# A change to a kernel

A Trainium2 kernel in raw Bass. Each change is traced through the code before it is run; then its result is given, and at the end why.

## The inputs

From the reference program:

~~~python
kernel_name = 'mk_macaron_d1_jaxref_r4_230e6f'
~~~

The reference program's inputs, by name, type and shape:

~~~text
L0_attn_X: float32 [1, 4096, 256]
L0_attn_Wq: float32 [256, 256]
L0_attn_Wk: float32 [256, 256]
L0_attn_Wv: float32 [256, 256]
L0_attn_Wo: float32 [256, 256]
L0_attn_We: float32 [32, 256]
L0_ffn_w_gate: float32 [704, 256]
L0_ffn_w_up: float32 [704, 256]
L0_ffn_w_down: float32 [256, 704]
~~~

## The kernel

This version passes the check below. Parts that the changes do not touch are left out, as marked.

~~~python
from contextlib import ExitStack, contextmanager
import numpy as np
import concourse.bass as bass
from concourse import mybir
F32 = mybir.dt.float32
F32R = mybir.dt.float32r
I32 = mybir.dt.int32
ALU = mybir.AluOpType
ACT = mybir.ActivationFunctionType
AX = mybir.AxisListType
P = 128
T = 4096
TT = T // P
D = 256
KD = D // P
H = 16
DK = D // H
DE = D // 8
I = 704
HI = I // 2
IP = 768
KI = IP // P
BLK = 16
QB = 512
NQB = T // QB
KT = T // P
QT = QB // P
KB = T // 512
STEPS = H * NQB
# ... lines 30 to 34 left out
        self.eng, self.sem, self.base, self.n = eng, sem, 0, 0
# ... lines 36 to 71 left out
        self.src, self.nb, self.xn, self.step = src, nb, xn, step
# ... lines 73 to 77 left out
        chain.step(dve.tensor_reduce(q.amax, blocks_of(q.src), AX.X, ALU.max, apply_absolute_value=True))
# ... lines 79 to 93 left out
    last = []
# ... lines 95 to 98 left out
def quant_back(pool, chain, q, dst, free=None):
# ... lines 100 to 108 left out
def weights_phase(nc, sem, weights, ident, sel, x_all, x_in, stats, out_w, dram, w_saved):
    wg, wu, wd, wq, wk, wv, wo, we = weights
    with ExitStack() as ctx:
        sb = lambda name, shape, dt=F32: ctx.enter_context(nc.sbuf_tensor(name, shape, dt))
# ... lines 113 to 125 left out
        ps = [ctx.enter_context(nc.psum_tensor(f"w_ps{n}", [P, 2, 512], F32)) for n in range(4)]
# ... lines 127 to 244 left out
def ffn_phase(nc, sem, tag, x_all, norm, ident, reload, w, out, w_saved):
    stats, mean, var, tmp, rstd, root = norm
    with ExitStack() as ctx:
        sb = lambda name, shape, dt=F32: ctx.enter_context(nc.sbuf_tensor(name + tag, shape, dt))
# ... lines 249 to 281 left out
        with nc.Block() as block:
# ... lines 283 to 418 left out
            def _(pe):
# ... lines 420 to 436 left out
                def turn_h(t):
# ... lines 438 to 440 left out
                    for k in range(KI):
                        last = pe.transpose(ht_ps[:, k // 3, (k % 3) * P:(k % 3 + 1) * P], hq[:, k * P:(k + 1) * P], ident[:, :])
                    last.then_inc(ht_ready, 1)
                def down(t):
# ... lines 445 to 447 left out
                    for k in range(KI):
                        last = three_products(pe, y_ps[:, 0:D], ht_hi[:, k, :], ht_lo[:, k, :], w["d_hi"][:, k, :], w["d_lo"][:, k, :],
# ... lines 450 to 467 left out
def projection_phase(nc, sem, x_all, norm, ident, w, v_all, scratch):
    stats, mean, var, tmp, rstd, root = norm
    with ExitStack() as ctx:
        sb = lambda name, shape, dt=F32: ctx.enter_context(nc.sbuf_tensor(name, shape, dt))
# ... lines 472 to 474 left out
        xt_ps = ctx.enter_context(nc.psum_tensor("p_xt_ps", [P, KD, QB], F32))
        out_ps = ctx.enter_context(nc.psum_tensor("p_out_ps", [P, 6, 512], F32))
        chain, var_ready, root_ready, rstd_ready = sem("p_chain"), sem("p_var_ready"), sem("p_root_ready"), sem("p_rstd_ready")
        xh_ready, xt_ready, xhi_ready, xlo_ready = sem("p_xh_ready"), sem("p_xt_ready"), sem("p_xhi_ready"), sem("p_xlo_ready")
        out_ready, hi_ready, lo_ready, v_copied = sem("p_out_ready"), sem("p_hi_ready"), sem("p_lo_ready"), sem("p_v_copied")
# ... lines 480 to 487 left out
        with nc.Block() as block:
            @block.sync
            def _(sp):
                def body(b, n):
                    cols = slice(b * QB, (b + 1) * QB) if isinstance(b, int) else bass.ds(b * QB, QB)
                    for slot in range(NS):
                        sp.wait_ge(hi_ready, NS * b + slot + 1)
                        sp.wait_ge(lo_ready, NS * b + slot + 1)
                        hi, lo = s_hi[n][:, slot, :].bitcast(F32), s_lo[n][:, slot, :].bitcast(F32)
                        if slot < 4:
                            name, rows = "qk"[slot // 2], slice(slot % 2 * P, (slot % 2 + 1) * P)
                            sp.dma_start(scratch[name + "_hi"][rows, cols], hi).then_inc(saved[n], 16)
                            sp.dma_start(scratch[name + "_lo"][rows, cols], lo).then_inc(saved[n], 16)
                        else:
                            dst, parts = (scratch["c_key"], (hi, lo, hi)) if slot == 4 else (scratch["c_query"], (hi, hi, lo))
                            for i, part in enumerate(parts):
                                sp.dma_start(dst[i * DE:(i + 1) * DE, cols], part[0:DE, :]).then_inc(saved[n], 16)
# ... lines 505 to 508 left out
            def _(dve):
                link = Chain(dve, chain)
                norm_scales(dve, link, norm, var_ready, root_ready).then_inc(rstd_ready, 1)
                dve.wait_ge(rstd_ready, 1)
                def x_norm(b):
                    if not is_first(b):
                        dve.wait_ge(xt_ready, b)
                    for j in range(QT):
                        t = b * QT + j
                        last = dve.tensor_scalar(xh[:, j, :], x_all[:, t, :], mean[:, bass.ds(t, 1)], rstd[:, bass.ds(t, 1)],
                                                 ALU.subtract, ALU.mult)
                    last.then_inc(xh_ready, 1)
                def x_lo(b, n):
                    dve.wait_ge(xhi_ready, b + 1)
                    dve.tensor_tensor(xt_lo[n][:, :, :], xt_ps[:, :, :], xt_hi[n][:, :, :].bitcast(F32), ALU.subtract).then_inc(xlo_ready, 1)
                def body(b, n):
                    if not isinstance(b, int) or b >= 2:
                        dve.wait_ge(saved[n], 8 * SAVES * (b - n))
                    for i, (bank, scale, slot) in enumerate(SPLITS):
                        if i == NEXT_AFTER - 1 and has_next(b):
                            x_norm(b + 1)
                        if i == NEXT_AFTER and has_next(b):
                            x_lo(b + 1, 1 - n)
                        dve.wait_ge(hi_ready, NS * b + i + 1)
                        dve.scalar_tensor_tensor(out=s_lo[n][:, slot, :], in0=out_ps[:, bank, :], scalar=scale, in1=s_hi[n][:, slot, :].bitcast(F32),
                                                 op0=ALU.mult, op1=ALU.subtract).then_inc(lo_ready, 1)
# ... lines 535 to 538 left out
            def _(act):
                act.wait_ge(var_ready, 1)
                act.activation(root, var, ACT.Sqrt).then_inc(root_ready, 1)
                def x_hi(b, n):
                    act.wait_ge(xt_ready, b + 1)
                    if not isinstance(b, int) or b >= 2:
                        act.wait_ge(out_ready, NP * (b - 1))
                    act.activation(xt_hi[n][:, :, :], xt_ps[:, :, :], ACT.Copy).then_inc(xhi_ready, 1)
                def body(b, n):
                    if not isinstance(b, int) or b >= 2:
                        act.wait_ge(saved[n], 8 * SAVES * (b - n))
                    for i, (bank, scale, slot) in enumerate(SPLITS):
                        if i == NEXT_AFTER and has_next(b):
                            x_hi(b + 1, 1 - n)
                        act.wait_ge(out_ready, NP * b + bank + 1)
                        if slot == 5:
                            act.wait_ge(lo_ready, NS * b + 5)
                        act.activation(s_hi[n][:, slot, :], out_ps[:, bank, :], ACT.Copy, scale=scale).then_inc(hi_ready, 1)
                    for v, bank in enumerate(V_BANKS):
                        act.wait_ge(out_ready, NP * b + len(PROD) + 1 + v)
                        for i in range(2):
                            last = act.activation(v_all[:, :, b * QT + 2 * v + i, :],
                                                  out_ps[:, bank, i * D:(i + 1) * D].rearrange("p (h i) -> p h i", h=H), ACT.Copy)
                        last.then_inc(v_copied, 1)
                x_hi(0, 0)
                in_pairs(act, NQB, body)
            @block.tensor
            def _(pe):
                def turn(b):
# ... lines 568 to 570 left out
                    for k in range(KD):
                        for j in range(QT):
                            last = pe.transpose(xt_ps[:, k, j * P:(j + 1) * P], xh[:, j, k * P:(k + 1) * P], ident[:, :])
                    last.then_inc(xt_ready, 1)
                def body(b, n):
                    pe.wait_ge(xlo_ready, b + 1)
                    for name, col, bank in PROD:
                        if bank == NEXT_AFTER and has_next(b):
                            turn(b + 1)
                        if not is_first(b):
                            pe.wait_ge(lo_ready, NS * (b - 1) + SPLIT_BY[bank])
                            if bank == V_BANKS[1]:
                                pe.wait_ge(v_copied, 2 * b)
                        cols = slice(col, col + P)
                        for k in range(KD):
                            last = three_products(pe, out_ps[:, bank, :], w[name + "_hi"][:, k, cols], w[name + "_lo"][:, k, cols],
                                                  xt_hi[n][:, k, :], xt_lo[n][:, k, :], k == 0, k == KD - 1)
                        last.then_inc(out_ready, 1)
                    for v, bank in enumerate(V_BANKS):
                        if v == 1:
                            pe.wait_ge(lo_ready, NS * b + SPLIT_BY[bank])
                        for i in range(2):
                            tok = slice((2 * v + i) * P, (2 * v + i + 1) * P)
                            for k in range(KD):
                                last = three_products(pe, out_ps[:, bank, i * D:(i + 1) * D], xt_hi[n][:, k, tok], xt_lo[n][:, k, tok],
                                                      w["v_hi"][:, k, :], w["v_lo"][:, k, :], k == 0, k == KD - 1)
# ... lines 597 to 659 stand in the diff
                link = Chain(pool, filled)
                for n in range(2):
# ... lines 662 to 668 stand in the diff
                    link(pool.memset(vh[n][:, :, DK:DK + 1], 1.0))
                def load_v(n, head):
                    pool.tensor_copy(vh[n][:, :, 0:DK], v_all[:, head, :, :]).then_inc(v_ready, 1)
                load_v(0, 0)
                load_v(1, 1)
                with pool.Fori(0, H // 2 - 1) as hp:
                    for n in range(2):
                        pool.wait_ge(pv_done, V_LEAD + NG * NQB * (2 * hp + n + 1))
# ... lines 677 to 714 stand in the diff
                    for j in range(QT):
                        sp.dma_start(scratch["attended"][bass.ds(s // NQB * DK, DK), bass.ds(s % NQB * QB + j * P, P)],
                                     result[n][32 * j:32 * j + DK, :]).then_inc(stored[n], 16)
                    sp.dma_start(scratch["sums"][bass.ds(s // NQB, 1), bass.ds(s % NQB * QB, QB)].rearrange("h (j t) -> (h j) t", j=QT),
                                 result[n][DK:P:32, :]).then_inc(stored[n], 16)
                for n in range(2):
                    sp.sem_inc(stored[n], R_LEAD)
                with sp.Fori(0, H // 2) as hp:
                    for kp in range(2):
# ... lines 724 to 729 stand in the diff
                                    store(s - 1, 1)
# ... lines 731 to 838 stand in the diff
                def take_sums(s):
                    act.wait_ge(pv_done, V_LEAD + NG * (s + 1))
                    act.wait_ge(fin_ready, F_LEAD + s)
                    act.activation(ot[:, :], o_ps[:, :], ACT.Copy).then_inc(ot_ready, 1)
                def take_result(s, n, earlier):
                    act.wait_ge(fin_ready, F_LEAD + s + 1)
                    act.wait_ge(stored[n], R_LEAD + STORES * earlier)
                    act.activation(result[n][:, :], o_fin, ACT.Copy).then_inc(result_ready, 1)
# ... lines 847 to 866 stand in the diff
                                with act.If(unless_first):
                                    take_result(s - 1, 1 - half, u + half - 1)
                steps(act, body)
                take_sums(STEPS - 1)
# ... lines 871 to 898 stand in the diff
    with ExitStack() as ctx:
        sb = lambda name, shape, dt=F32: ctx.enter_context(nc.sbuf_tensor(name, shape, dt))
        sums, inv = sb("o_sums", [P, QB]), sb("o_inv", [P, QB])
        at, scale, at_hi, at_lo = [[sb(f"o_{part}{n}", [P, KD, QB], dt) for n in range(2)]
                                   for part, dt in [("at", F32), ("scale", F32), ("at_hi", F32R), ("at_lo", F32R)]]
        y_ps = [ctx.enter_context(nc.psum_tensor(f"o_y_ps{n}", [P, QT, D], F32)) for n in range(2)]
        reload, sums_loaded, inv_ready, inv_saved = sem("o_reload"), sem("o_sums_loaded"), sem("o_inv_ready"), sem("o_inv_saved")
        loaded, at_ready, ahi_ready, alo_ready = [sem(f"o_loaded{n}") for n in range(2)], sem("o_at_ready"), sem("o_ahi_ready"), sem("o_alo_ready")
        y_ready, x_done, stats_done = sem("o_y_ready"), sem("o_x_done"), sem("o_stats_done")
        LOADS = 16 * KD * 2
        tiled = lambda rows: rows.rearrange("h (c t) -> (h c) t", t=QB)
        with nc.Block() as block:
            @block.sync
            def _(sp):
                sp.dma_start(sums[:, :], tiled(scratch["sums"])).then_inc(sums_loaded, 16)
                for name in w_dram:
                    sp.dma_start(w[name][:, :, :].bitcast(F32), w_dram[name]).then_inc(reload, 16)
                def load_values(b, n):
                    tok = slice(b * QB, (b + 1) * QB) if isinstance(b, int) else bass.ds(b * QB, QB)
                    for k in range(KD):
                        sp.dma_start(at[n][:, k, :], scratch["attended"][k * P:(k + 1) * P, tok]).then_inc(loaded[n], 16)
                def load_scales(b, n):
                    tok = slice(b * QB, (b + 1) * QB) if isinstance(b, int) else bass.ds(b * QB, QB)
                    heads = P // DK
                    for k in range(KD):
                        src = scratch["inv_sums"][k * heads:(k + 1) * heads, tok].unsqueeze(1).to_broadcast([heads, DK, QB])
                        sp.dma_start(scale[n][:, k, :], src).then_inc(loaded[n], 16)
                def body(b, n):
                    if has_next(b):
                        if not is_first(b):
                            sp.wait_ge(alo_ready, b)
                        load_values(b + 1, 1 - n)
                        load_scales(b + 1, 1 - n)
                load_values(0, 0)
                sp.wait_ge(inv_ready, 1)
                sp.dma_start(tiled(scratch["inv_sums"]), inv[:, :]).then_inc(inv_saved, 16)
                sp.wait_ge(inv_saved, 16)
                load_scales(0, 0)
                in_pairs(sp, NQB, body)
# ... lines 938 to 940 left out
            def _(act):
                def at_top(b, n):
                    act.wait_ge(at_ready, b + 1)
                    if not isinstance(b, int) or b >= 2:
                        act.wait_ge(y_ready, b - 1)
                    act.activation(at_hi[n][:, :, :], at[n][:, :, :], ACT.Copy).then_inc(ahi_ready, 1)
                in_pairs(act, NQB, at_top)
            @block.tensor
            def _(pe):
                pe.wait_ge(reload, 16 * len(w_dram))
                def body(b, n):
                    pe.wait_ge(alo_ready, b + 1)
                    if not isinstance(b, int) or b >= 2:
                        pe.wait_ge(x_done, b - 1)
                    for j in range(QT):
                        tok = slice(j * P, (j + 1) * P)
                        for k in range(KD):
                            last = three_products(pe, y_ps[n][:, j, :], at_hi[n][:, k, tok], at_lo[n][:, k, tok], w["o_hi"][:, k, :], w["o_lo"][:, k, :],
                                                  k == 0, k == KD - 1)
                    last.then_inc(y_ready, 1)
                in_pairs(pe, NQB, body)
            @block.vector
            def _(dve):
                def divide(b, n):
                    dve.wait_ge(loaded[n], LOADS * (b // 2 + 1) if isinstance(b, int) else LOADS // 2 * (b - n) + LOADS)
                    dve.tensor_tensor(at[n][:, :, :], at[n][:, :, :], scale[n][:, :, :], ALU.mult).then_inc(at_ready, 1)
                def split(b, n):
                    dve.wait_ge(ahi_ready, b + 1)
                    dve.tensor_tensor(at_lo[n][:, :, :], at[n][:, :, :], at_hi[n][:, :, :].bitcast(F32), ALU.subtract).then_inc(alo_ready, 1)
                def body(b, n):
                    if has_next(b):
                        divide(b + 1, 1 - n)
                    dve.wait_ge(y_ready, b + 1)
                    xb = x_all[:, b * QT:(b + 1) * QT, :] if isinstance(b, int) else x_all[:, bass.ds(b * QT, QT), :]
                    dve.tensor_tensor(xb, y_ps[n][:, :, :], xb, ALU.add).then_inc(x_done, 1)
                    if has_next(b):
                        split(b + 1, 1 - n)
                    dve.wait_ge(x_done, b + 1)
                    for j in range(QT):
                        dve.bn_stats(stats[:, b * QT + j, :], x_all[:, b * QT + j, :]).then_inc(stats_done, 1)
# ... lines 981 to 984 left out
                in_pairs(dve, NQB, body)
                dve.wait_ge(stats_done, TT)
def macaron_kernel(nc, x, wq, wk, wv, wo, we, w_gate, w_up, w_down, out):
    with ExitStack() as ctx:
        sem = lambda name: ctx.enter_context(nc.semaphore(name))
        def sbufs(stack, shapes):
            return {name: stack.enter_context(nc.sbuf_tensor(name, shape, dt)) for name, (shape, dt) in shapes.items()}
        FFN_W = {"gu_hi": ([P, KD, 2 * I], F32R), "gu_lo": ([P, KD, 2 * I], F32R), "d_hi": ([P, KI, D], F32R), "d_lo": ([P, KI, D], F32R)}
        OUT_W = {"o_hi": ([P, KD, D], F32R), "o_lo": ([P, KD, D], F32R)}
        ATTN_W = {f"{n}_{part}": ([P, KD, P if n == "e" else D], F32R) for n in "qkve" for part in ("hi", "lo")}
        dram = {name: nc.dram_tensor("saved_" + name, shape, F32, kind="Internal").ap() for name, (shape, dt) in {**FFN_W, **OUT_W}.items()}
        scratch = {name: nc.dram_tensor("scratch_" + name, [rows, T], F32, kind="Internal").ap()
                   for name, rows in [("q_hi", D), ("q_lo", D), ("k_hi", D), ("k_lo", D), ("c_key", 3 * DE), ("c_query", 3 * DE),
                                      ("attended", D), ("sums", H), ("inv_sums", H)]}
        keep = sbufs(ctx, {"x_all": ([P, TT, D], F32), "ident": ([P, P], F32), "sel": ([P, 32], F32), "stats": ([P, TT, 6], F32),
                           "mean": ([P, TT], F32), "var": ([P, TT], F32), "tmp": ([P, TT], F32), "rstd": ([P, TT], F32), "root": ([P, TT], F32)})
        x_all, ident, sel = keep["x_all"], keep["ident"], keep["sel"]
        norm = (keep["stats"], *(keep[n][:, :] for n in ("mean", "var", "tmp", "rstd", "root")))
        w_saved, ffn_reload = sem("w_saved"), sem("ffn_reload")
        with ExitStack() as values:
            v_all = values.enter_context(nc.sbuf_tensor("v_all", [P, H, TT, DK], F32))
            with ExitStack() as attn_w:
                w = sbufs(attn_w, ATTN_W)
                with ExitStack() as ffn_w:
                    wf, wo_split = sbufs(ffn_w, FFN_W), sbufs(ffn_w, OUT_W)
                    weights_phase(nc, sem, (w_gate, w_up, w_down, wq, wk, wv, wo, we), ident, sel, x_all, x, keep["stats"],
# ... lines 1011 to 1017 stand in the diff
            output_phase(nc, sem, x_all, norm, {n: dram[n] for n in OUT_W}, {n: wo_2[n + "_2"] for n in OUT_W}, scratch,
                         {n: dram[n] for n in FFN_W}, {n: wf_2[n + "_2"] for n in FFN_W}, ffn_reload)
            ffn_phase(nc, sem, "_2", x_all, norm, ident, (ffn_reload, 16 * len(FFN_W)), {n: wf_2[n + "_2"] for n in FFN_W}, out, None)
INS = ["L0_attn_X", "L0_attn_Wq", "L0_attn_Wk", "L0_attn_Wv", "L0_attn_Wo", "L0_attn_We", "L0_ffn_w_gate", "L0_ffn_w_up", "L0_ffn_w_down"]
def kernel(**inputs):
    import concourse.bacc as bacc
    from concourse.bass_utils import run_bass_kernel_spmd
    nc = bacc.Bacc("TRN2", target_bir_lowering=False, num_devices=1)
    arrays, args = {}, []
    for name in INS:
        a = np.ascontiguousarray(inputs[name])
        arrays[f"in_{name}"] = a
        args.append(nc.dram_tensor(f"in_{name}", a.shape, mybir.dt.from_np(a.dtype), kind="ExternalInput").ap())
    args.append(nc.dram_tensor("out_x", (1, T, D), F32, kind="ExternalOutput").ap())
    macaron_kernel(nc, *args)
    return run_bass_kernel_spmd(nc, [arrays], core_ids=[0]).results[0]["out_x"]
~~~

## The check

Each version is built for the chip and then run in the instruction-level simulator with its race detector on. The run must end, and the outputs must be finite and agree with the reference within bounds. A version can fail by a data race, a semaphore race, a deadlock, NaN or inf, wrong values, a read of memory that it has not written, or a refusal by the build. The simulator fills memory that was never written with NaN and refuses most reads of bytes that still belong to an earlier tile. The race detector takes semaphore waits and drains, with what follows from them, as order. Queue order serves between TensorE's matmuls and transposes, except in the row-tile case below; on another engine it does not order a compute instruction's write after an earlier compute instruction's read, whatever the distance. It also counts as data races, when nothing orders them, two engines on one PSUM bank and 32-partition quadrant, reads included; two matmuls from different row tiles of one tiling mode into one bank and quadrant; and two Pool instructions in which different Q7 cores both read or both write the same 16 partitions, the cores being counted from each operand's start partition. A wait on an engine's compute instruction covers its earlier compute instructions. Most reads of SBUF or PSUM bytes last written under another tensor's name are refused, padding included.

## Change 1, to the kernel above

~~~diff
--- before.py
+++ after.py
@@ -597,63 +597,62 @@
                         last.then_inc(out_ready, 1)
                 turn(0)
                 in_pairs(pe, NQB, body)
-FINE = 4
-COARSE = 2
-RING = 8
-GROUP = 4
-NG = KT // GROUP
-TURN_AT = 28
-FINISH_AT = 10
-RESULT_AT = 13
-def attention_phase(nc, sem, sel, ident, v_all, scratch):
+COARSE = 3
+RING = 4
+GROUP = 2
+PAIRS = KT // 2
+NG = PAIRS // GROUP
+UNITS = QT * KB
+AHEAD = 8
+FINISH_AFTER = 15
+SUMS_AFTER = 1
+RESULT_AFTER = 2
+HALF = P // 2
+M_ROW = 2 * DK
+def attention_phase(nc, sem, sel, v_all, scratch):
     with ExitStack() as ctx:
         sb = lambda name, shape, dt=F32: ctx.enter_context(nc.sbuf_tensor(name, shape, dt))
-        key_a, key_b = [sb(f"key_a{n}", [P, T], F32R) for n in range(2)], [sb(f"key_b{n}", [P, T], F32R) for n in range(2)]
-        query_a, query_b = [sb(f"query_a{n}", [P, QB], F32R) for n in range(2)], [sb(f"query_b{n}", [P, QB], F32R) for n in range(2)]
+        key_a, key_b = [sb(f"key_a{n}", [P, T // 2], F32R) for n in range(2)], [sb(f"key_b{n}", [P, T // 2], F32R) for n in range(2)]
+        key_c = sb("key_c", [P, T // 2], F32R)
+        query_a, query_b, query_c = [[sb(f"query_{part}{n}", [P, QB], F32R) for n in range(2)] for part in "abc"]
         max_query = [sb(f"max_query{n}", [P, QB], F32R) for n in range(2)]
         vh = [sb(f"vh{n}", [P, KT, 32]) for n in range(2)]
-        probs = sb("probs", [P, RING, QB])
+        probs = sb("probs", [P, RING, 2, QB])
         ot = sb("ot", [P, QB])
-        tops = sb("tops", [P, QT, KB])
-        neg_max = sb("neg_max", [P, QT])
-        max_hi = sb("max_hi", [P, QT], F32R)
-        max_parts = sb("max_parts", [P, QT, 2])
+        tops = [sb(f"tops{n}", [P, QT, KB]) for n in range(2)]
+        neg_max = [sb(f"neg_max{n}", [P, QT], F32R) for n in range(2)]
         result = [sb(f"result{n}", [P, P]) for n in range(2)]
-        fine = [ctx.enter_context(nc.psum_tensor(f"fine{n}", [P, QB], F32)) for n in range(FINE)]
+        fine = [ctx.enter_context(nc.psum_tensor(f"fine{n}", [P, 2, QB], F32)) for n in range(2)]
         coarse = [ctx.enter_context(nc.psum_tensor(f"coarse{n}", [P, 512], F32)) for n in range(COARSE)]
         o_ps = ctx.enter_context(nc.psum_tensor("o_ps", [P, QB], F32))
-        misc = ctx.enter_context(nc.psum_tensor("misc", [P, 512], F32))
-        first_banks = coarse + fine
-        o_fin = misc[:, 0:P]
-        m_ps = coarse[0][0:2, :]
-        M_ROWS = slice(32, 34)
+        o_fin = coarse[(FINISH_AFTER + 1) % COARSE][:, 0:P]
+        half_rows = lambda r, first, count: slice(r * HALF + first, r * HALF + first + count)
         filled, v_filled = sem("filled"), sem("v_filled")
-        c_loaded = [sem(f"c_loaded{n}") for n in range(2)]
+        c_loaded = sem("c_loaded")
         k_loaded, kb_loaded = [[sem(f"{name}_loaded{n}") for n in range(2)] for name in ("k", "kb")]
         q_loaded = [sem(f"q_loaded{n}") for n in range(2)]
-        mq_loaded = [sem(f"mq_loaded{n}") for n in range(2)]
+        mq_loaded, m_loaded = [[sem(f"{name}_loaded{n}") for n in range(2)] for name in ("mq", "m")]
         v_ready = sem("v_ready")
         fine_ready, probs_ready, pv_done = sem("fine_ready"), sem("probs_ready"), sem("pv_done")
-        coarse_ready, tops_ready, neg_ready, hi_ready, parts_ready, m_turned, m_ready = (
-            sem("coarse_ready"), sem("tops_ready"), sem("neg_ready"), sem("hi_ready"), sem("parts_ready"), sem("m_turned"), sem("m_ready"))
+        coarse_ready, tops_ready, neg_ready = sem("coarse_ready"), sem("tops_ready"), sem("neg_ready")
         ot_ready, fin_ready, result_ready = sem("ot_ready"), sem("fin_ready"), sem("result_ready")
         stored = [sem(f"stored{n}") for n in range(2)]
-        P_LEAD, V_LEAD, F_LEAD, N_LEAD, O_LEAD = FINE, RING // GROUP, 1, 1, 1
+        P_LEAD, V_LEAD, F_LEAD, N_LEAD, O_LEAD = 2, RING // GROUP, 1, 1, 1
         STORES = 16 * (QT + 1)
         R_LEAD = 2 * STORES
-        K_DMAS, KB_DMAS, Q_DMAS, MQ_DMAS = 32, 16, 64, 48
+        C_DMAS, K_DMAS, KB_DMAS, Q_DMAS, MQ_DMAS, M_DMAS = 16 * 6, 16 * 4, 16 * 2, 16 * 10, 16 * 6, 16 * 2 * QT
         def steps(eng, body):
             pairs = NQB // 2
             with eng.Fori(0, H // 2) as hp:
                 for kp in range(2):
                     u = (hp * 2 + kp) * pairs
-                    body(hp, u, 0, kp, last_keys=1 - kp, unless_first=hp if kp == 0 else None, next_head=False)
-                    body(hp, u, 1, kp, last_keys=kp, unless_first=None, next_head=False)
+                    body(hp, u, 0, kp, last_keys=1 - kp, unless_first=hp if kp == 0 else None, ends=NQB)
+                    body(hp, u, 1, kp, last_keys=kp, unless_first=None, ends=NQB - 1)
                     with eng.Fori(1, pairs - 1) as i:
-                        body(hp, u + i, 0, kp, last_keys=kp, unless_first=None, next_head=False)
-                        body(hp, u + i, 1, kp, last_keys=kp, unless_first=None, next_head=False)
-                    body(hp, u + pairs - 1, 0, kp, last_keys=kp, unless_first=None, next_head=False)
-                    body(hp, u + pairs - 1, 1, kp, last_keys=kp, unless_first=None, next_head=True)
+                        body(hp, u + i, 0, kp, last_keys=kp, unless_first=None, ends=NQB - 2)
+                        body(hp, u + i, 1, kp, last_keys=kp, unless_first=None, ends=NQB - 2)
+                    body(hp, u + pairs - 1, 0, kp, last_keys=kp, unless_first=None, ends=2)
+                    body(hp, u + pairs - 1, 1, kp, last_keys=kp, unless_first=None, ends=1)
         with nc.Block() as block:
             @block.gpsimd
             def _(pool):
@@ -662,7 +661,8 @@
                     link(pool.memset(query_b[n][:, :].bitcast(F32), 0.0))
                 for n in range(2):
                     link(pool.memset(key_b[n][:, :].bitcast(F32), 0.0))
-                    link(pool.memset(key_b[n][M_ROWS, :].bitcast(F32), 1.0))
+                    for r in range(2):
+                        link(pool.memset(key_b[n][half_rows(r, M_ROW, 1), :].bitcast(F32), 1.0))
                 link = Chain(pool, v_filled)
                 for n in range(2):
                     link(pool.memset(vh[n][:, :, :], 0.0))
@@ -677,38 +677,58 @@
                         load_v(n, 2 * hp + n + 2)
             @block.sync
             def _(sp):
+                def every_other(rows, r):
+                    return rows.rearrange("d (b two c) -> two d b c", two=2, c=P)[r]
+                def in_blocks(rows):
+                    return rows.bitcast(F32).rearrange("d (b c) -> d b c", c=P)
                 def load_keys_b(n, head):
-                    sp.dma_start(key_b[n][0:DK, :].bitcast(F32), scratch["k_hi"][bass.ds(head * DK, DK), :]).then_inc(kb_loaded[n], 16)
+                    for r in range(2):
+                        src = scratch["k_hi"][bass.ds(head * DK, DK), :]
+                        sp.dma_start(in_blocks(key_b[n][half_rows(r, 0, DK), :]), every_other(src, r)).then_inc(kb_loaded[n], 16)
                 def load_keys_a(n, head):
-                    rows = bass.ds(head * DK, DK)
-                    sp.dma_start(key_a[n][0:DK, :].bitcast(F32), scratch["k_hi"][rows, :]).then_inc(k_loaded[n], 16)
-                    sp.dma_start(key_a[n][DK:2 * DK, :].bitcast(F32), scratch["k_lo"][rows, :]).then_inc(k_loaded[n], 16)
+                    for r in range(2):
+                        for i, name in enumerate(("k_hi", "k_lo")):
+                            src = scratch[name][bass.ds(head * DK, DK), :]
+                            sp.dma_start(in_blocks(key_a[n][half_rows(r, i * DK, DK), :]), every_other(src, r)).then_inc(k_loaded[n], 16)
                 def where(s):
                     if isinstance(s, int):
                         return slice(s // NQB * DK, (s // NQB + 1) * DK), slice(s % NQB * QB, (s % NQB + 1) * QB)
                     return bass.ds((s // NQB) % H * DK, DK), bass.ds(s % NQB * QB, QB)
                 def load_operand_a(n, buffers, s, loaded):
                     rows, cols = where(s)
-                    sp.dma_start(buffers[n][0:DK, :].bitcast(F32), scratch["q_hi"][rows, cols]).then_inc(loaded[n], 16)
-                    sp.dma_start(buffers[n][DK:2 * DK, :].bitcast(F32), scratch["q_hi"][rows, cols]).then_inc(loaded[n], 16)
-                    sp.dma_start(buffers[n][2 * DK:P, :].bitcast(F32), scratch["c_query"][:, cols]).then_inc(loaded[n], 16)
-                def load_queries_b(n, s):
+                    for r in range(2):
+                        for i in range(2):
+                            sp.dma_start(buffers[n][half_rows(r, i * DK, DK), :].bitcast(F32), scratch["q_hi"][rows, cols]).then_inc(loaded[n], 16)
+                        sp.dma_start(buffers[n][half_rows(r, DE, DE), :].bitcast(F32), scratch["c_query"][0:DE, cols]).then_inc(loaded[n], 16)
+                def load_queries(n, s):
+                    load_operand_a(n, query_a, s, q_loaded)
                     rows, cols = where(s)
-                    sp.dma_start(query_b[n][0:DK, :].bitcast(F32), scratch["q_lo"][rows, cols]).then_inc(q_loaded[n], 16)
+                    for r in range(2):
+                        sp.dma_start(query_c[n][half_rows(r, 0, HALF), :].bitcast(F32), scratch["c_query"][DE:DE + HALF, cols]).then_inc(q_loaded[n], 16)
+                        sp.dma_start(query_b[n][half_rows(r, 0, DK), :].bitcast(F32), scratch["q_lo"][rows, cols]).then_inc(q_loaded[n], 16)
+                def load_max(s, n):
+                    sp.wait_ge(neg_ready, s + 1)
+                    with nc.allow_non_contiguous_dma(reason="the maxima lie one to a partition"):
+                        for r in range(2):
+                            for j in range(QT):
+                                sp.dma_start(query_b[n][half_rows(r, M_ROW, 1), j * P:(j + 1) * P].bitcast(F32),
+                                             neg_max[n][:, j:j + 1].bitcast(F32)).then_inc(m_loaded[n], 16)
                 load_keys_a(0, 0)
                 load_operand_a(0, max_query, 0, mq_loaded)
-                for n in range(2):
-                    sp.dma_start(key_a[n][2 * DK:P, :].bitcast(F32), scratch["c_key"]).then_inc(c_loaded[n], 16)
-                load_operand_a(0, query_a, 0, q_loaded)
+                for r in range(2):
+                    for n in range(2):
+                        sp.dma_start(in_blocks(key_a[n][half_rows(r, DE, DE), :]), every_other(scratch["c_key"][0:DE, :], r)).then_inc(c_loaded, 16)
+                    sp.dma_start(in_blocks(key_c[half_rows(r, 0, HALF), :]), every_other(scratch["c_key"][DE:DE + HALF, :], r)).then_inc(c_loaded, 16)
                 load_operand_a(1, max_query, 1, mq_loaded)
-                load_operand_a(1, query_a, 1, q_loaded)
+                sp.wait_ge(filled, 2)
+                load_queries(0, 0)
                 load_keys_a(1, 1)
                 for n in range(2):
-                    sp.wait_ge(filled, 2 * n + 4)
+                    sp.wait_ge(filled, 3 * n + 5)
                     load_keys_b(n, n)
-                    load_queries_b(n, n)
-                sp.wait_ge(coarse_ready, QT * KB)
+                sp.wait_ge(coarse_ready, UNITS // 2)
                 load_operand_a(0, max_query, 2, mq_loaded)
+                load_max(0, 0)
                 def store(s, n):
                     sp.wait_ge(result_ready, N_LEAD + s + 1)
                     s = (s + STEPS) % STEPS
@@ -724,6 +744,8 @@
                         with sp.Fori(0, NQB // 2) as i:
                             for half in range(2):
                                 s = sp.snap((hp * 2 + kp) * NQB + 2 * i + half)
+                                sp.wait_ge(probs_ready, P_LEAD + PAIRS * s)
+                                load_queries(1 - half, s + 1)
                                 if half == 1:
                                     store(s - 1, 0)
                                 elif kp == 1:
@@ -731,108 +753,103 @@
                                 else:
                                     with sp.If(hp + i):
                                         store(s - 1, 1)
-                                sp.wait_ge(fine_ready, KT * (s + 1))
-                                load_operand_a(half, query_a, s + 2, q_loaded)
-                                load_queries_b(half, s + 2)
+                                sp.wait_ge(coarse_ready, UNITS // 2 * (s + 2))
                                 load_operand_a(1 - half, max_query, s + 3, mq_loaded)
+                                load_max(s + 1, 1 - half)
+                        sp.wait_ge(probs_ready, P_LEAD + PAIRS * NQB * (hp * 2 + kp + 1))
                         load_keys_a(kp, (hp * 2 + kp + 2) % H)
                         load_keys_b(kp, (hp * 2 + kp + 2) % H)
                 for n in range(2):
                     sp.wait_ge(k_loaded[n], K_DMAS * (H // 2 + 1))
                     sp.wait_ge(kb_loaded[n], KB_DMAS * (H // 2 + 1))
-                    sp.wait_ge(q_loaded[n], Q_DMAS * (STEPS // 2 + 1))
+                    sp.wait_ge(q_loaded[n], Q_DMAS * (STEPS // 2 + 1 - n))
                     sp.wait_ge(mq_loaded[n], MQ_DMAS * (STEPS // 2 + 2 - n))
+                    sp.wait_ge(m_loaded[n], M_DMAS * (STEPS // 2 + 1 - n))
                 store(STEPS - 1, 1)
                 for n in range(2):
                     sp.wait_ge(stored[n], R_LEAD + STORES * STEPS // 2)
             @block.tensor
             def _(pe):
-                def max_product(bank, n, keys, idx):
-                    q, kb = idx // KB, idx % KB
-                    pe.matmul(bank[:, :], max_query[n][:, q * P:(q + 1) * P], key_a[keys][:, kb * 512:(kb + 1) * 512],
-                              start=True, stop=True).then_inc(coarse_ready, 1)
-                def max_scores(s, n, keys, idx):
+                def max_scores(t, n, keys, idx):
                     if idx == 0:
-                        pe.wait_ge(m_ready, s)
-                    pe.wait_ge(tops_ready, QT * KB * s + idx - COARSE + 1)
-                    max_product(coarse[idx % COARSE], n, keys, idx)
-                def turn_max(s):
-                    pe.wait_ge(parts_ready, s + 1)
-                    for q in range(QT):
-                        last = pe.transpose(m_ps[:, q * P:(q + 1) * P], max_parts[:, q, :], ident[:, :])
-                    last.then_inc(m_turned, 1)
-                def scores_a(s, half, kp, kt):
-                    pe.wait_ge(probs_ready, P_LEAD + KT * s + kt - FINE + 1)
-                    pe.matmul(fine[kt % FINE][:, :], key_a[kp][:, kt * P:(kt + 1) * P], query_a[half][:, :], start=True, stop=False)
-                def scores_b(half, kp, kt):
-                    pe.matmul(fine[kt % FINE][:, :], key_b[kp][:, kt * P:(kt + 1) * P], query_b[half][:, :],
-                              start=False, stop=True).then_inc(fine_ready, 1)
+                        pe.wait_ge(mq_loaded[n], MQ_DMAS * ((t - n) // 2 + 1) if isinstance(t, int) else MQ_DMAS // 2 * (t - n) + MQ_DMAS)
+                    for i in (idx, idx + 1):
+                        if i == FINISH_AFTER + COARSE:
+                            pe.wait_ge(result_ready, t)
+                        elif not isinstance(t, int) or t > 0 or i >= COARSE:
+                            behind = COARSE if i <= FINISH_AFTER or i > FINISH_AFTER + COARSE else COARSE - 1
+                            pe.wait_ge(tops_ready, UNITS * t + i - behind + 1)
+                    for i in (idx, idx + 1):
+                        bank = coarse[(i if i <= FINISH_AFTER else i + 1) % COARSE]
+                        q, r, kb = i // KB, i % 2, i % KB // 2
+                        last = pe.matmul(bank[:, :], max_query[n][half_rows(r, 0, HALF), q * P:(q + 1) * P],
+                                         key_a[keys][half_rows(r, 0, HALF), kb * 512:(kb + 1) * 512], start=True, stop=True)
+                    last.then_inc(coarse_ready, 1)
+                def scores(s, half, kp, i):
+                    cols = slice(i * P, (i + 1) * P)
+                    pe.wait_ge(probs_ready, P_LEAD + PAIRS * s + i - 1)
+                    for r in range(2):
+                        pe.matmul(fine[i % 2][:, r, :], key_a[kp][half_rows(r, 0, HALF), cols], query_a[half][half_rows(r, 0, HALF), :], start=True, stop=False)
+                    for r in range(2):
+                        pe.matmul(fine[i % 2][:, r, :], key_c[half_rows(r, 0, HALF), cols], query_c[half][half_rows(r, 0, HALF), :], start=False, stop=False)
+                    if i == 0:
+                        pe.wait_ge(m_loaded[half], M_DMAS // 2 * (s - half) + M_DMAS)
+                    for r in range(2):
+                        last = pe.matmul(fine[i % 2][:, r, :], key_b[kp][half_rows(r, 0, M_ROW + 1), cols], query_b[half][half_rows(r, 0, M_ROW + 1), :],
+                                         start=False, stop=True)
+                    last.then_inc(fine_ready, 1)
                 def times_v(s, kp, g):
-                    pe.wait_ge(probs_ready, P_LEAD + KT * s + GROUP * (g + 1))
+                    pe.wait_ge(probs_ready, P_LEAD + PAIRS * s + GROUP * (g + 1))
                     if g == 0:
                         pe.wait_ge(ot_ready, O_LEAD + s)
-                    for j in range(GROUP):
-                        kt = GROUP * g + j
-                        last = pe.matmul(o_ps[32 * j:32 * (j + 1), :], vh[kp][:, kt, :], probs[:, kt % RING, :], start=g == 0, stop=g == NG - 1)
+                    for j in range(2 * GROUP):
+                        kt = 2 * GROUP * g + j
+                        last = pe.matmul(o_ps[32 * j:32 * (j + 1), :], vh[kp][:, kt, :], probs[:, kt // 2 % RING, kt % 2, :], start=g == 0, stop=g == NG - 1)
                     last.then_inc(pv_done, 1)
                 def finish(s):
                     pe.wait_ge(ot_ready, O_LEAD + s + 1)
-                    pe.wait_ge(result_ready, N_LEAD + s)
+                    pe.wait_ge(tops_ready, UNITS * (s + 2) + FINISH_AFTER + 2 - COARSE)
                     for j in range(QT):
                         last = pe.matmul(o_fin[32 * j:32 * (j + 1), :], sel[:, :], ot[:, j * P:(j + 1) * P], start=True, stop=True)
                     last.then_inc(fin_ready, 1)
                 pe.sem_inc(pv_done, V_LEAD)
                 pe.sem_inc(fin_ready, F_LEAD)
                 pe.wait_ge(k_loaded[0], K_DMAS)
-                pe.wait_ge(mq_loaded[0], MQ_DMAS)
-                pe.wait_ge(c_loaded[0], 16)
-                for idx in range(QT * KB):
-                    if idx >= len(first_banks):
-                        pe.wait_ge(tops_ready, idx - len(first_banks) + 1)
-                    max_product(first_banks[idx % len(first_banks)], 0, 0, idx)
-                turn_max(0)
-                pe.wait_ge(kb_loaded[0], KB_DMAS)
-                pe.wait_ge(c_loaded[1], 16)
-                def body(hp, u, half, kp, last_keys, unless_first, next_head):
+                pe.wait_ge(c_loaded, C_DMAS)
+                for idx in range(0, UNITS, 2):
+                    max_scores(0, 0, 0, idx)
+                for idx in range(0, AHEAD, 2):
+                    max_scores(1, 1, 0, idx)
+                def body(hp, u, half, kp, last_keys, unless_first, ends):
                     s = pe.snap(2 * u + half)
-                    n_max = 0
-                    def max_next():
-                        nonlocal n_max
-                        if n_max < QT * KB:
-                            max_scores(s + 1, 1 - half, 1 - kp if next_head else kp, n_max)
-                            n_max += 1
+                    def before(work):
+                        if unless_first is None:
+                            work()
+                        else:
+                            with pe.If(unless_first):
+                                work()
                     pe.wait_ge(q_loaded[half], Q_DMAS * (u + 1))
-                    pe.wait_ge(mq_loaded[1 - half], MQ_DMAS * (u + 1 + half))
-                    if next_head:
-                        pe.wait_ge(k_loaded[1 - kp], K_DMAS * (hp + 1 + kp))
-                        pe.wait_ge(kb_loaded[1 - kp], KB_DMAS * (hp + 1 + kp))
-                    else:
-                        pe.wait_ge(v_ready, 2 * hp + kp + 1)
-                    pe.wait_ge(m_ready, s + 1)
-                    for kt in range(KT):
-                        scores_a(s, half, kp, kt)
-                        scores_b(half, kp, kt)
-                        max_next()
-                        if kt == 2:
-                            if unless_first is None:
-                                times_v(s - 1, last_keys, NG - 1)
-                            else:
-                                with pe.If(unless_first):
-                                    times_v(s - 1, last_keys, NG - 1)
-                            max_next()
-                        elif kt % GROUP == 2:
-                            times_v(s, kp, kt // GROUP - 1)
-                            if kt == FINISH_AT:
-                                if unless_first is None:
-                                    finish(s - 1)
-                                else:
-                                    with pe.If(unless_first):
-                                        finish(s - 1)
-                            max_next()
-                        if kt == TURN_AT:
-                            turn_max(s + 1)
+                    pe.wait_ge(v_ready, 2 * hp + kp + 1)
+                    if ends == NQB:
+                        pe.wait_ge(kb_loaded[kp], KB_DMAS * (hp + 1))
+                    for i in range(PAIRS):
+                        scores(s, half, kp, i)
+                        unit = 2 * i + AHEAD
+                        if unit < UNITS:
+                            max_scores(s + 1, 1 - half, 1 - kp if ends == 1 else kp, unit)
+                        else:
+                            if unit == UNITS and ends == 2:
+                                pe.wait_ge(k_loaded[1 - kp], K_DMAS * (hp + 1 + kp))
+                            max_scores(s + 2, half, 1 - kp if ends <= 2 else kp, unit - UNITS)
+                        if i == GROUP - 1:
+                            before(lambda: times_v(s - 1, last_keys, NG - 1))
+                        elif i % GROUP == GROUP - 1:
+                            if unit + 1 == FINISH_AFTER:
+                                before(lambda: finish(s - 1))
+                            times_v(s, kp, i // GROUP - 1)
                 steps(pe, body)
                 times_v(STEPS - 1, 1, NG - 1)
+                pe.wait_ge(tops_ready, UNITS * (STEPS + 1) + AHEAD)
                 finish(STEPS - 1)
             @block.scalar
             def _(act):
@@ -847,20 +864,20 @@
                 act.sem_inc(result_ready, N_LEAD)
                 act.sem_inc(probs_ready, P_LEAD)
                 act.sem_inc(ot_ready, O_LEAD)
-                def body(hp, u, half, kp, last_keys, unless_first, next_head):
+                def body(hp, u, half, kp, last_keys, unless_first, ends):
                     s = act.snap(2 * u + half)
-                    for kt in range(KT):
-                        act.wait_ge(fine_ready, KT * s + kt + 1)
-                        if kt % GROUP == 0:
-                            act.wait_ge(pv_done, V_LEAD + NG * s + kt // GROUP - RING // GROUP + 1)
-                        act.activation(probs[:, kt % RING, :], fine[kt % FINE][:, :], ACT.Exp).then_inc(probs_ready, 1)
-                        if kt == 4:
+                    for i in range(PAIRS):
+                        act.wait_ge(fine_ready, PAIRS * s + i + 1)
+                        if i % GROUP == 0:
+                            act.wait_ge(pv_done, V_LEAD + NG * s + (i - RING) // GROUP + 1)
+                        act.activation(probs[:, i % RING, :, :], fine[i % 2][:, :, :], ACT.Exp).then_inc(probs_ready, 1)
+                        if i == SUMS_AFTER:
                             if unless_first is None:
                                 take_sums(s - 1)
                             else:
                                 with act.If(unless_first):
                                     take_sums(s - 1)
-                        if kt == RESULT_AT:
+                        if i == RESULT_AFTER:
                             if unless_first is None:
                                 take_result(s - 1, 1 - half, u + half - 1)
                             else:
@@ -871,28 +888,30 @@
                 take_result(STEPS - 1, 1, STEPS // 2 - 1)
             @block.vector
             def _(dve):
-                def reduce_max(s, idx, banks):
-                    dve.wait_ge(coarse_ready, QT * KB * s + idx + 1)
-                    dve.tensor_reduce(tops[:, idx // KB, idx % KB:idx % KB + 1], banks[idx % len(banks)][:, :], AX.X, ALU.max).then_inc(tops_ready, 1)
-                def max_rows(s, n):
-                    dve.wait_ge(tops_ready, QT * KB * (s + 1))
-                    dve.tensor_reduce(neg_max[:, :], tops[:, :, :], AX.X, ALU.max, negate=True).then_inc(neg_ready, 1)
-                    dve.wait_ge(neg_ready, s + 1)
-                    dve.tensor_copy(max_hi[:, :], neg_max[:, :]).then_inc(hi_ready, 1)
-                    dve.wait_ge(hi_ready, s + 1)
-                    dve.tensor_copy(max_parts[:, :, 0], max_hi[:, :].bitcast(F32))
-                    dve.tensor_tensor(max_parts[:, :, 1], neg_max[:, :], max_hi[:, :].bitcast(F32), ALU.subtract).then_inc(parts_ready, 1)
-                    dve.wait_ge(m_turned, s + 1)
-                    dve.tensor_copy(query_b[n][M_ROWS, :], m_ps).then_inc(m_ready, 1)
-                for idx in range(QT * KB):
-                    reduce_max(0, idx, first_banks)
-                dve.wait_ge(filled, 2)
+                def reduce_max(t, n, idx):
+                    if idx % 2 == 0:
+                        dve.wait_ge(coarse_ready, UNITS // 2 * t + idx // 2 + 1)
+                    bank = coarse[(idx if idx <= FINISH_AFTER else idx + 1) % COARSE]
+                    dve.tensor_reduce(tops[n][:, idx // KB, idx % KB:idx % KB + 1], bank[:, :], AX.X, ALU.max).then_inc(tops_ready, 1)
+                def max_rows(t, n):
+                    dve.wait_ge(tops_ready, UNITS * (t + 1))
+                    if not isinstance(t, int) or t >= 2:
+                        dve.wait_ge(m_loaded[n], M_DMAS // 2 * (t - n))
+                    dve.tensor_reduce(neg_max[n][:, :], tops[n][:, :, :], AX.X, ALU.max, negate=True).then_inc(neg_ready, 1)
+                for idx in range(UNITS):
+                    reduce_max(0, 0, idx)
+                reduce_max(1, 1, 0)
                 max_rows(0, 0)
-                def body(hp, u, half, kp, last_keys, unless_first, next_head):
+                for idx in range(1, AHEAD):
+                    reduce_max(1, 1, idx)
+                def body(hp, u, half, kp, last_keys, unless_first, ends):
                     s = dve.snap(2 * u + half)
-                    for idx in range(QT * KB):
-                        reduce_max(s + 1, idx, coarse)
+                    for idx in range(AHEAD, UNITS):
+                        reduce_max(s + 1, 1 - half, idx)
+                    reduce_max(s + 2, half, 0)
                     max_rows(s + 1, 1 - half)
+                    for idx in range(1, AHEAD):
+                        reduce_max(s + 2, half, idx)
                 steps(dve, body)
 def output_phase(nc, sem, x_all, norm, w_dram, w, scratch, ffn_dram, ffn_w, ffn_reload):
     stats = norm[0]
@@ -1011,7 +1030,7 @@
                                   {**w, **wf, **wo_split}, dram, w_saved)
                     ffn_phase(nc, sem, "_1", x_all, norm, ident, None, wf, None, (w_saved, 16 * len(dram)))
                 projection_phase(nc, sem, x_all, norm, ident, w, v_all, scratch)
-            attention_phase(nc, sem, sel, ident, v_all, scratch)
+            attention_phase(nc, sem, sel, v_all, scratch)
         with ExitStack() as result:
             again = lambda shapes: sbufs(result, {n + "_2": s for n, s in shapes.items()})
             wo_2, wf_2 = again(OUT_W), again(FFN_W)
~~~

### Trace

1. Hunks in order.
   - Constants and allocations: RING 4, GROUP 2, PAIRS 16, NG 8, UNITS 32, AHEAD 8. Keys are halved into [P, 2048]. `key_c` and `query_c` are new; `tops` and `neg_max` are doubled. PSUM is `fine` 2x2 banks, `coarse` 3, `o_ps` 1; `misc` is gone and `o_fin` lies in a coarse bank. New semaphore `m_loaded`; `mq_loaded` is kept; the hi, parts, turned and m semaphores are removed. `steps` passes `ends`.
   - Pool: ones go to row 32 of each 64-row half of `key_b`.
   - Sync: loads are per half, `load_max` moves the maxima by DMA, and waits move to `probs_ready` and `coarse_ready`.
   - PE: row-tiled products, paired maxima running ahead, moved `finish`, new tail wait.
   - Act: pairs of banks per Exp.
   - DVE: `reduce_max`, `max_rows` and a run-ahead loop.
   - The call drops `ident`.

2. PSUM space and banks: 4 + 3 + 1 = 8 banks, exactly full. `fine[n][:, r, :]` is one 2 KiB bank per r, so row tiles at 0 and 64 never share a fine bank. The K=33 product (rows 0..32 of a half) starts at the same partitions, 0 or 64. Closed by `fine[i % 2][:, r, :]`.

3. Coarse banks. Unit i uses slot i up to 15, the finish slot is 16, and unit i uses slot i+1 after that; 33 slots make a multiple of 3. Units 14 and 15 use banks 2 and 0, and units 16 and 17 use banks 2 and 0. `o_fin` is `coarse[16 % 3]`, bank 1.
   - Unit 16 waits for 15 reductions (through unit 14, same bank); unit 17 waits for 16.
   - Unit 18 follows the finish in bank 1 and waits `result_ready` at t. `take_result(t-2)` brings it to 1 + (t-2) + 1 = t.
   - For t = 0 or 1 there is no finish, and unit 13 is the last user of bank 1; unit 17's wait for 16 reductions covers it.
   - Next-step unit 0 waits 32t-2, which covers unit 29 in slot 30, bank 0.
   Different row tiles taking turns in one bank are therefore separated by a DVE read and a wait.

4. Operands. `every_other` gives half r the key tiles 2b+r; `kt // 2 % RING, kt % 2` matches `probs` and `vh`. Each half holds k_hi, k_lo and c_key hi against q_hi, q_hi and c_query hi. `key_c` holds lo, hi against hi, lo. `key_b` supplies k_hi against q_lo, and 1.0 against the negated maximum. Rows 16..31 are zero from the memsets. Rounding the maximum to F32R shifts numerators and sums alike.

5. Is `load_max` legal, [128,1] into [1,128]? The kept `load_scales` copies a [8,16,512] view into [128,512], so differing shapes with equal counts are already accepted there. The Trainium skill does not say whether a max reduction into F32R is refused by a builder; that stays a small doubt.

6. DMA counts. C: 6 copies, 96. K: 4, 64. KB: 2, 32. Q: 6+4, 160. MQ: 6, 96. M: 8, 128. All equal the constants. Pool's `filled` reaches 5 after `key_b[0]` and 8 after `key_b[1]`, as `3 * n + 5` asks. Totals at the end: q 0..STEPS, mq 0..STEPS+2, m 0..STEPS; the closing waits agree for both n.

7. Buffer reuse. `load_queries(1 - half, s + 1)` waits for all Exps through s-1, so the scores of s-1 are done. The keys reload after all Exps of their head. Does `reduce_max(s + 2, half, 0)` overwrite `tops[half]` while `max_rows(s)` reads it? Its `coarse_ready` follows PE's `m_loaded[half]` wait for s, which follows `neg_ready` at s+1. Ordered. `neg_max[n]` at t waits `M_DMAS // 2 * (t - n)`, the loads through t-2. Ordered.

8. Probs ring and fine banks. Exp i=0 of step s waits for 8s-1 groups (group 6 of s-1 has freed slots 0 and 1); i=4 waits for 8s+1. Scores i waits `P_LEAD + 16s + i - 1`, meaning Exp i-2 is complete. Closed.

9. Progress in a middle step s. PE i=1 issues `times_v(s-1, ..., 7)`; Act i=1 takes the sums. PE i=3 has unit = 14, so `unit + 1 == FINISH_AFTER` and `finish(s-1)` runs. It needs `tops_ready` at 32(s+1)+14. DVE has units 8..13 of t = s+1 available then, because PE issued units 12 and 13 at i=2. Act i=2 takes the result; PE i=5 can place unit 18. At i=12 PE issues unit 0 of s+2, whose `mq_loaded` came from the previous Sync trip. DVE then does `max_rows(s+1)` and Sync loads it. No cycle here.

10. Head change. With `ends == 2`, PE waits at unit 32 for `k_loaded[1 - kp]` at K_DMAS*(hp+1+kp); that load was issued before this head's Sync loop (or in the preamble). With `ends == NQB`, `kb_loaded[kp]` is also earlier. Closed.

11. The tail. How many `tops_ready` increments exist in all? DVE's preamble gives 32 for t=0, one for unit 0 of t=1 and seven more: 40. Each of the 128 bodies gives 24 + 1 + 7 = 32. The total is 40 + 32*128 = 4136 = 32*(STEPS+1) + 8. PE's new line `pe.wait_ge(tops_ready, UNITS * (STEPS + 1) + AHEAD)` asks for 4136 and is met.

12. Then `finish(STEPS - 1)` runs the same function, with `pe.wait_ge(tops_ready, UNITS * (s + 2) + FINISH_AFTER + 2 - COARSE)`. With s = 127 this is 32*129 + 15 + 2 - 3 = 4128 + 14 = 4142. Can six more increments come? The run-ahead of t = STEPS+1 stops at units 0..7, on PE (i = 12..15 of the last body) and on DVE (`range(1, AHEAD)`). No lead `sem_inc` for `tops_ready` is printed, and its only incrementer is `reduce_max`. A hidden lead of 6 is also ruled out, since it would let PE overwrite unread banks and defeat step 3's waits.

13. Consequence. PE stops at 4136 < 4142 before the last `finish` matmuls. `fin_ready` never reaches `F_LEAD + STEPS`, so Act stays in `take_result(STEPS - 1, ...)`. Sync stays in `store(STEPS - 1, 1)`, and the block never ends. This holds on every schedule.

14. Weighing: no earlier race or unwritten read was found in steps 3 to 10. The F32R reduction output is a small build doubt. The certain fault is the last `finish`, whose own wait exceeds all the reductions ever made by six. Forecast: the run goes through all 128 steps and then hangs.

Verdict before the run: it deadlocks (chance of passing: 3 in 100).

### Result

The version deadlocked.

~~~text
DeadlockException: Deadlock detected!
simulate(): machine quiescent with 21 timeline(s) still parked — deadlock:
  The program has branches, so an instruction said to be still to come may never run.
  Core 0: PE is stuck at I-8134 (Matmult, kernel.py:813): tops_ready (Sem185) is 4136 and must be >= 4142. Everything found on this core that adds to it has run; DVE I-10696 (TensorReduce, kernel.py:895) is the last in program order.
  Core 0: DVE is stuck at I-10709 (EventSemaphore, just before kernel.py:1001): barrier_Pool_Activation_PE_DVE_SP_release (Sem97) is 0 and must be >= 1. PL I-10714 (EventSemaphore) would add 4, but comes 1 instruction after I-10713, where PL is stuck; 2 more instructions would add to it.
  Core 0: SP is stuck at I-3893 (DMACopy, kernel.py:736): result_ready (Sem189) is 128 and must be >= 129. ACT I-9469 (Activation, kernel.py:863) would add 1, but comes 1 instruction after I-9468, where ACT is stuck.
  Core 0: PL is stuck at I-10713 (EventSemaphore): barrier_Pool_Activation_PE_DVE_SP_gather (Sem96) is 1 and must be >= 4. SP I-10710 (Drain, just before kernel.py:932) would add 1, but comes 7 instr
~~~

## Trying a fix

Steps 11 to 13 found this fault: PE's `tops_ready` stands at 4136 and must be 4142, the wait inside `finish(STEPS - 1)`. The bank-reuse wait belongs to the loop's call; the tail already has its own, for all 4136.

~~~diff
--- before.py
+++ after.py
@@ -809,5 +809,4 @@
                 def finish(s):
                     pe.wait_ge(ot_ready, O_LEAD + s + 1)
-                    pe.wait_ge(tops_ready, UNITS * (s + 2) + FINISH_AFTER + 2 - COARSE)
                     for j in range(QT):
                         last = pe.matmul(o_fin[32 * j:32 * (j + 1), :], sel[:, :], ot[:, j * P:(j + 1) * P], start=True, stop=True)
@@ -846,4 +845,5 @@
                         elif i % GROUP == GROUP - 1:
                             if unit + 1 == FINISH_AFTER:
+                                pe.wait_ge(tops_ready, UNITS * (s + 1) + FINISH_AFTER + 2 - COARSE)
                                 before(lambda: finish(s - 1))
                             times_v(s, kp, i // GROUP - 1)
~~~

Each loop call keeps the count 32(s+1)+14, through unit 13, the last user of bank 1. It is now also awaited at s = 0, where PE has issued units 12 and 13 at i = 2, so 46 is reachable. At the tail 4136 covers every reduction before `o_fin` is written. The remaining risk is a fault the hang hid: wrong values, or a race in the last result or the output phase. None was found. Chance of passing: 88 in 100.

The patched version passed the check.

The pass confirms that the run ends, the outputs agree and no race hid behind the hang. The patched version was not run on a chip. The patch cures the fault: each `finish` keeps a wait for its bank. It orders slightly more than needed in the first step, where no `finish` runs, yet PE waits for 46 reductions. It gives up no part of the change.

## Why change 1 failed

The deciding rule is arithmetic in the code: a wait above all increments ever made never passes. The threshold in `finish` was written for the loop, where the run-ahead goes on past unit 13; after the loop it stops at unit 7. The earlier kernel kept `o_fin` in `misc` and waited there on `ot_ready` and `result_ready`, both of which the tail could meet. A chip would hang too; the Trainium skill's page "Debugging Trainium Hangs" names unsatisfiable semaphore waits as a cause (not run).

The trace in hindsight. Steps 11 and 12 decided it, and the chain of step 13 through Act to SP holds as well. The build doubt of step 5, over the F32R reduction and the one-partition DMA, is settled for this check: the failing version was built and reached its tail, and the patched version, which keeps those lines unchanged, passed. Step 12 dismissed a hidden lead on `tops_ready` by argument, and the reported count confirms it. No deciding line was left out.

To carry over. When a helper with a semaphore threshold is called both inside a pipelined loop and after it, total every increment the run ever makes and compare it with the threshold at the last call, where the run-ahead has stopped short.
